# A change to a kernel

A Trainium2 kernel in raw Bass. Each change is traced through the code before it is run; then its result is given, and at the end why.

## The inputs

The reference program's inputs, by name, type and shape:

~~~text
x: float32 [8, 128, 256]
ctx_512: float32 [8, 128, 64]
L0_attn_Wq: float32 [256, 256]
L0_attn_bq: float32 [256]
L0_attn_Wk: float32 [256, 256]
L0_attn_bk: float32 [256]
L0_attn_Wv: float32 [256, 256]
L0_attn_bv: float32 [256]
L0_attn_Wo: float32 [256, 256]
L0_attn_bo: float32 [256]
L0_ffn_gate_w: float32 [8, 256]
L0_ffn_W: float32 [256, 256]
L0_ffn_atoms: float32 [64, 2048]
L0_ffn_expert_atom_weights: float32 [8, 64]
L0_ffn_importance: float32 [8, 2048]
L0_ffn_mask_idx: int32 [2048]
L1_attn_Wq: float32 [256, 256]
L1_attn_Wk: float32 [64, 256]
L1_attn_Wv: float32 [64, 256]
L1_attn_Wo: float32 [256, 256]
L1_xattn_Wq: float32 [256, 256]
L1_xattn_Wkv_expand: float32 [512, 64]
L1_xattn_Wout: float32 [256, 256]
L1_ffn_gate_w: float32 [256, 32]
L1_ffn_w_gate: float32 [32, 256, 176]
L1_ffn_w_up: float32 [32, 256, 176]
L1_ffn_w_down: float32 [32, 176, 256]
L1_ffn_sw_gate: float32 [256, 352]
L1_ffn_sw_up: float32 [256, 352]
L1_ffn_sw_down: float32 [352, 256]
~~~

## The kernel

This version passes the check below. Parts that the changes do not touch are left out, as marked.

~~~python
from contextlib import ExitStack
import numpy as np
import concourse.bass as bass
from concourse import mybir
F32 = mybir.dt.float32
F32R = mybir.dt.float32r
BF16 = mybir.dt.bfloat16
I32 = mybir.dt.int32
U32 = mybir.dt.uint32
ALU = mybir.AluOpType
ACT = mybir.ActivationFunctionType
AX = mybir.AxisListType
B, S, D = 8, 128, 256
KT = D // 128
# ... lines 15 to 31 left out
COL = 32
class Cfg:
# ... lines 34 to 41 left out
    def values(self, vaug):
        if self.wide:
            return vaug[:, 0:16 * COL].rearrange("p (h r) -> p h r", r=COL)[:, :, 0:self.d + 1]
        halves = vaug[:, 0:2 * (4 * COL + COL // 2)].rearrange("p (s z) -> p s z", s=2)
        return halves[:, :, 0:4 * COL].rearrange("p s (m r) -> p s m r", r=COL)[:, :, :, 0:self.d + 1]
# ... lines 47 to 50 left out
    def stationary(self, vaug, kv):
        at = kv * COL if self.wide else kv // 4 * (4 * COL + COL // 2) + kv % 4 * COL - kv // 4 * (COL // 2)
        return vaug[:, at:at + COL]
# ... lines 54 to 72 left out
def attention(nc, cfgs, T, F):
    V = B * len(cfgs)
    FFN_AT, FFN_HOSTS = 2 * B, B // 2
# ... lines 76 to 78 left out
    before = [sum(n[:v]) for v in range(V + 1)]
    place = [v if v < FFN_AT else v + FFN_HOSTS for v in range(V)]
    at_place = {p: v for v, p in enumerate(place)}
    def unit(w):
        return at_place.get(w, -1)
# ... lines 84 to 87 left out
    def expert_bank(t, q):
        return T.STB[q % 2] if t == 0 else (T.PV, T.STB[0], T.STB[1])[(4 * (t - 1) + q) % 3]
# ... lines 90 to 93 left out
    def tile_of(w, c):
        return 2 * (w - FFN_AT) + c // 2 if FFN_AT <= w < FFN_AT + FFN_HOSTS else None
# ... lines 96 to 104 left out
    with Stage(nc, "at") as stage, ExitStack() as ctx:
# ... lines 106 to 114 left out
        k_ready = sem("k_ready")
        v_ready = sem("v_ready")
        v_cleared = sem("v_cleared")
        v_ones = sem("v_ones")
        s_done = sem("s_done")
        max_done = sem("max_done")
        nm_hi = sem("nm_hi")
        nm_split = sem("nm_split")
        nmt_done = sem("nmt_done")
        nm_copied = sem("nm_copied")
        st_done = sem("st_done")
        exp_done = sem("exp_done")
        pv_done = sem("pv_done")
        pvs_copied = sem("pvs_copied")
        pvt_done = sem("pvt_done")
        rec_done = sem("rec_done")
        att_ready = sem("att_ready")
        at_done = sem("at_done")
        at_copied = sem("at_copied")
        out_done = sem("out_done")
        bias_done = sem("bias_done")
        res_done = sem("res_done")
        stat_done = sem("stat_done")
        aggr_done = sem("aggr_done")
        var_done = sem("var_done")
        rstd_done = sem("rstd_done")
        ln_done = sem("ln_done")
        placed = sem("placed")
        rope_a = sem("rope_a")
        table_back = sem("table_back")
        first_loaded = sem("first_loaded")
        second_loaded = sem("second_loaded")
        third_loaded = sem("third_loaded")
        sparse_loaded = sem("sparse_loaded")
        cleared = sem("cleared")
        zeroed = sem("zeroed")
        v = sem("v")
        eaw_done = sem("eaw_done")
        eaw_on_pe = sem("eaw_on_pe")
        eq_ready = sem("eq_ready")
        eq_used = sem("eq_used")
        columns_ready = sem("columns_ready")
        b_k_ready = sem("b_k_ready")
        m_ready = sem("m_ready")
        f_xt_done = sem("f_xt_done")
        f_xt_copied = sem("f_xt_copied")
        base_done = sem("base_done")
        base_used = sem("base_used")
        pair_done = sem("pair_done")
        added = sem("added")
        f_step = sem("f_step")
        f_stat = sem("f_stat")
        f_normed = sem("f_normed")
        weight_exp = sem("weight_exp")
        f_var_done = sem("f_var_done")
        f_rstd_done = sem("f_rstd_done")
        block = ctx.enter_context(nc.Block())
        PA, PB, M, PV = T.PA, T.PB, T.M, T.PV
        ST = NS // 128
        EQUAL_AT, PER = B + 1, 3
# ... lines 175 to 180 stand in the diff
        def s_pair(w, c):
            nxt, soon = unit(w + 1), unit(w + 2)
            if c == hosted(w) - 1 and has(soon):
                return soon, 0
            if has(nxt) and c + 1 < n[nxt]:
                return nxt, c + 1
            return None
        def t_pair(w, c):
            v = unit(w)
            return (v, c) if has(v) and c < n[v] else None
        def previous(w, c):
            if c == 0:
                return t_pair(w - 1, hosted(w - 1) - 1)
            return t_pair(w, c - 1)
        def vaug(v):
            return (T.vaug_wide if own[v].wide else T.vaug)[v % 3]
        @block.sync
        def _(sp):
            for dst, src in first:
                sp.dma_start(dst, src).then_inc(first_loaded, 16)
            for dst, src in third:
                sp.dma_start(dst, src).then_inc(third_loaded, 16)
            for dst, src in sparse:
                sp.dma_start(dst, src).then_inc(sparse_loaded, 16)
            sp.wait_ge(cleared, 1)
            for j in range(KT):
                sp.dma_start(F.table[j * 128 * 256:(j + 1) * 128 * 256, :].rearrange("(p r) e -> p (r e)", p=128),
                             F.m_re[:, j, :]).then_inc(zeroed, 16)
            later = later_loads(T.arrays, T)
            for dst, src in later:
                sp.dma_start(dst, src).then_inc(T.later_loaded, 16)
            T.later_count = 16 * len(later)
            sp.wait_ge(T.low_cleared, 1)
            sp.wait_ge(placed, ST * 16)
            for j in range(KT):
                sp.dma_start(F.m_re[:, j, :], F.table[j * 128 * 256:(j + 1) * 128 * 256, :]
                             .rearrange("(p r) e -> p (r e)", p=128)).then_inc(table_back, 16)
            T.low_count = load_units(T.arrays, T, range(LOW), sp, T.low_loaded)
        @block.tensor
        def _(pe):
            def transpose_x(m):
                if not (has(m) and own[m].project):
                    return
                if m > 0:
                    pe.wait_ge(q_ready, m)
                    pe.wait_ge(v_ready, m)
                else:
                    pe.wait_ge(first_loaded, 16 * len(first))
                if m == 1:
                    pe.wait_ge(third_loaded, 16 * len(third))
                if own[m] is ATTN1:
                    pe.wait_ge(f_normed, m - FFN_AT + 1)
                elif m >= B:
                    pe.wait_ge(ln_done, m - B + 1)
                pe.sem_inc(T.passed, 1)
                for j in range(KT):
                    last = pe.transpose(PA[:, j * 128:(j + 1) * 128], T.x_all[:, m % B, j * 128:(j + 1) * 128], T.ident[:])
                if not own[m].own_kv:
                    last = pe.transpose(PA[0:CTX, 256:384], T.c_all[:, m % B, :], T.ident[:])
                last.then_inc(xt_done, 1)
            def project(m):
# ... lines 242 to 248 left out
                if cfg is ATTN1:
# ... lines 250 to 254 left out
                wq = T.a0_wqk if cfg is ATTN0 else T.x1_wq
# ... lines 256 to 258 left out
                for a in range(2):
                    if cfg is ATTN0:
# ... lines 261 to 267 left out
            def project_v(m):
# ... lines 269 to 273 left out
                if own[m] is ATTN0:
# ... lines 275 to 279 left out
            def transpose_qk(m):
# ... lines 281 to 292 left out
                for g in range(4):
                    pe.transpose(PA[:, g * 128:(g + 1) * 128], T.qs[m % 3][:, g, :], T.ident[:])
                pe.transpose(PB[:, 0:128], T.qs[m % 3][:, 4, :], T.ident[:]).then_inc(t2_done, 1)
# ... lines 296 to 306 left out
            def scores_t(v, c, u, r, e):
# ... lines 308 to 313 left out
                elif r == 0 and e == 0:
# ... lines 315 to 328 left out
            def fill(w, c):
                s, t = s_pair(w, c), t_pair(w, c)
                if s:
                    v, i = s
                    p = before[v] + i
                    if i == 0:
                        pe.wait_ge(q_ready, v + 1)
                        pe.wait_ge(k_ready, v + 1)
                    for u in range(2):
                        if p > 0:
                            pe.wait_ge(max_done, 2 * (p - 1) + u + 1)
                        if own[v].causal:
                            mask(SB[u], u, (T.mask_qk, 0, 128), (T.mask_qk, 0, 64), 64)
                if t:
                    v, i = t
                    p = before[v] + i
                    if i == 0:
                        pe.wait_ge(nm_copied, v + 1)
                        if v == FFN_AT:
                            pe.wait_ge(added, B * E0)
                    for u in range(2):
                        if p > 0:
                            pe.wait_ge(exp_done, 2 * (p - 1) + u + 1)
                        if own[v].causal:
                            mask(STB[u], u, (T.mask_kq, 64, 128), (T.mask_kq, 0, 128), 0)
                for r in range(2):
                    if s:
                        for u in range(2):
                            last = scores(*s, u, r)
                            if r == 1:
                                last.then_inc(s_done, 1)
                    if t:
                        for e in range(2):
                            for u in range(2):
                                last = scores_t(*t, u, r, e)
                                if last:
                                    last.then_inc(st_done, 1)
                if t and own[t[0]].wide:
                    for slot in range(4):
                        for u in range(2):
                            last = subtract_max(*t, u, slot)
                            if slot == 3:
                                last.then_inc(st_done, 1)
            def transpose_maxima(m):
                if not has(m):
                    return
                if own[m].wide:
                    pe.wait_ge(nm_split, nth(m, wide))
                else:
                    pe.wait_ge(max_done, 2 * before[m + 1])
                pe.wait_ge(k_ready, len([p for p in place if p <= place[m] + 1]))
                if own[m].wide:
                    pe.transpose(PB[:, 0:128], T.nm[:, :].bitcast(F32), T.ident[:]).then_inc(nmt_done, 1)
                    return
                for g in range(4):
                    last = pe.transpose(PB[:, g * 128:(g + 1) * 128], T.qs[m % 3][:, g, :], T.ident[:])
                last.then_inc(nmt_done, 1)
            def values(pair):
                if not pair:
                    return
                v, c = pair
                cfg, t = own[v], before[v] + c
# ... lines 391 to 397 stand in the diff
                        if cfg.wide:
                            u, kv, slot, first = x // 2, 8 * r + 4 * c + x, 2 * r + x % 2, c == 0 and r == 0
                            quarter, at = kv % 4, kv // 4
                        else:
                            u, kv, slot, first = r, 4 * (c % 2) + 2 * r + c // 2, x, c == 0 and r == 0
                            quarter, at = x, kv % 4
                        last = pe.matmul(PV[quarter * COL:(quarter + 1) * COL, at * 128:(at + 1) * 128], cfg.stationary(vaug(v), kv),
                                         T.pt[2 * (t % 2) + u][:, slot * 128:(slot + 1) * 128], start=first, stop=c == n[v] - 1, skip_group_check=True)
                last.then_inc(pv_done, 1)
            def transpose_pv(m):
# ... lines 408 to 415 stand in the diff
                    return
                pe.wait_ge(att_ready, m + 1)
                if m > 0:
                    pe.wait_ge(res_done, m)
                else:
                    pe.wait_ge(v, 7)
                for j in range(KT):
                    last = pe.transpose(M[:, j * 128:(j + 1) * 128], T.att[:, j * 128:(j + 1) * 128], T.ident[:])
                last.then_inc(at_done, 1)
            def project_out(m):
                if not (has(m) and own[m].out):
                    return
                pe.wait_ge(at_copied, nth(m, with_out))
                for j in range(KT):
                    last = pe.matmul(M[:, 0:256], T.atT[:, j * 128:(j + 1) * 128], T.wo[own[m].name][:, j, :],
                                     start=(j == 0), stop=(j == KT - 1))
                last.then_inc(out_done, 1)
            def transpose_atoms():
                pe.wait_ge(v, 3)
                pe.transpose(M[0:ATOMS, 384:384 + E0], F.eaw[:], T.ident[0:E0, 0:E0]).then_inc(eaw_on_pe, 1)
            def expert_atoms():
                pe.wait_ge(v, 4)
                for t in range(ST):
                    last = pe.matmul(M[:, 384 + t * E0:384 + (t + 1) * E0], F.atoms[:, t * 128:(t + 1) * 128], F.eawT[:],
                                     start=True, stop=True)
                last.then_inc(eaw_on_pe, 1)
            def add_equal(t):
                if t == 0:
                    pe.wait_ge(v, 12)
                    pe.wait_ge(res_done, B)
                pe.wait_ge(eq_ready, t + 1)
                for u in range(ST):
                    last = pe.matmul(M[:, u * 24:(u + 1) * 24], F.eq[t % EQ][:, u * 128:(u + 1) * 128],
                                     F.w3[:, t, :], start=(t == 0 and u == 0), stop=(t == ST - 1), skip_group_check=True)
                last.then_inc(eq_used, 1)
            def ffn_transpose(t):
                if t == B:
                    return
# ... lines 454 to 459 stand in the diff
            def ffn_base(t):
                if t == B:
                    return
                if t == 0:
                    pe.wait_ge(T.later_loaded, T.later_count)
                pe.wait_ge(f_xt_copied, t + 1)
                for j in range(KT):
                    last = pe.matmul(M[:, 0:264], F.xT[t % 2][:, j * 128:(j + 1) * 128], T.f0_wg[:, j, :],
                                     start=(j == 0), stop=(j == KT - 1))
                last.then_inc(base_done, 1)
            def ffn_pair(t, q):
                p = 4 * t + q
                if p == 0:
                    pe.wait_ge(exp_done, 2 * before[FFN_AT])
                    pe.wait_ge(m_ready, 2)
                if p == 4:
                    pe.wait_ge(att_ready, FFN_AT)
                elif p >= 2:
                    pe.wait_ge(added, emptied(t, q))
                for j in range(KT):
                    last = pe.matmul(expert_bank(t, q)[:, :], F.xT[t % 2][:, j * 128:(j + 1) * 128], F.m[:, j, 2 * q:2 * q + 2, :],
                                     start=(j == 0), stop=(j == KT - 1))
                last.then_inc(pair_done, 1)
            def ffn(w, c):
                t = tile_of(w, c)
                if w == FFN_AT - 1 and c == 2:
                    ffn_transpose(0)
                elif w == FFN_AT - 1 and c == 3:
                    ffn_base(0)
                elif t is not None and c % 2 == 0:
                    ffn_pair(t, 0)
                    ffn_pair(t, 1)
                    ffn_transpose(t + 1)
                elif t is not None:
                    ffn_pair(t, 2)
# ... lines 495 to 501 stand in the diff
                    project(unit(w + 2))
                    transpose_qk(unit(w + 2))
                    values(previous(w, c))
                    project_v(unit(w + 2))
                    transpose_pv(unit(w - 1))
                elif count == 2:
                    transpose_att(unit(w - 1))
                    values(previous(w, c))
                    transpose_maxima(unit(w + 1))
                    transpose_x(unit(w + 3))
                    project_out(unit(w - 1))
                elif c == 0:
# ... lines 514 to 519 stand in the diff
                elif c == 2:
                    values(previous(w, c))
                    transpose_att(unit(w - 1))
                else:
                    project_out(unit(w - 1))
                    values(previous(w, c))
                    transpose_maxima(unit(w + 1))
                    transpose_x(unit(w + 3))
                ffn(w, c)
                if (w, c) == (-1, 1):
                    transpose_atoms()
                if (w, c) == (0, 1):
                    expert_atoms()
                for t in range(PER * (cycle(w, c) - 1), PER * cycle(w, c)):
                    if 0 <= t < ST:
                        add_equal(t)
        @block.scalar
        def _(act):
            def copy_xt(m):
                if not (has(m) and own[m].project):
                    return
                act.wait_ge(xt_done, nth(m, projected))
                last = act.activation(T.xT[:, 0:256], PA[:, 0:256], ACT.Copy)
                if not own[m].own_kv:
                    last = act.activation(T.xT[0:CTX, 256:384], PA[0:CTX, 256:384], ACT.Copy)
                last.then_inc(xt_copied, 1)
            def copy_q(m, wide):
                if not has(m) or own[m] is ATTN0 or own[m].wide != wide:
                    return
                if wide:
                    act.wait_ge(proj_done, nth(m, projected))
                else:
                    act.wait_ge(t2_done, nth(m, narrow))
                width = 256 if wide else 512
                act.activation(T.qT[m % 3][:, 0:width], PA[:, 0:width], ACT.Copy).then_inc(q_ready, 1)
            def copy_v(m, cfgs):
                if not has(m) or own[m] not in cfgs:
                    return
                if m % B < 3:
                    act.wait_ge(v_ones, 6)
                if own[m] is CROSS1:
                    act.wait_ge(vproj_done, nth(m, projected_v))
                    v = PA[:, 0:256]
                elif own[m] is ATTN1:
                    act.wait_ge(proj_done, nth(m, projected))
                    v = PB[:, 0:64]
                else:
                    if m % B >= 3:
                        act.wait_ge(pv_done, before[m - 2])
                    v = T.c_all[:, m % B, :]
                act.activation(own[m].values(vaug(m))[..., 0:own[m].d], own[m].kv_heads(v), ACT.Copy).then_inc(v_ready, 1)
            def exponentials(pair):
                if not pair:
                    return
                v, c = pair
                t = before[v] + c
                if t >= 2:
                    act.wait_ge(pv_done, t - 1)
                for u in range(2):
                    act.wait_ge(st_done, 2 * t + u + 1)
                    act.activation(T.pt[2 * (t % 2) + u][:, :], STB[u][:, :], ACT.Exp, scale=own[v].scale).then_inc(exp_done, 1)
            def copy_pv(m):
# ... lines 582 to 584 left out
                act.activation(T.pvs[:, :], PV[:, :], ACT.Copy).then_inc(pvs_copied, 1)
# ... lines 586 to 593 left out
            def copy_att(m):
# ... lines 595 to 597 left out
                act.activation(T.atT[:], M[:, 0:256], ACT.Copy).then_inc(at_copied, 1)
            def ffn_xt(t):
# ... lines 600 to 606 left out
                act.activation(F.xT[t % 2][:], M[:, 0:256], ACT.Copy).then_inc(f_xt_copied, 1)
# ... lines 608 to 612 left out
            def ffn(w, c):
                t = tile_of(w, c)
                if w == FFN_AT - 1 and c == 3:
                    ffn_xt(0)
                elif t == 0 and c == 0:
                    ffn_weight(0)
                elif t is not None and c % 2 == 1:
# ... lines 620 to 623 left out
            for w, c, count in hosts:
                exponentials(t_pair(w, c))
                ffn(w, c)
                if count == 2 and c == 0:
# ... lines 628 to 631 left out
                elif count == 2:
# ... lines 633 to 635 left out
                elif c == 0:
# ... lines 637 to 639 left out
                elif c == 1:
                    copy_q(unit(w + 2), False)
                    copy_v(unit(w + 2), (CROSS1,))
                elif c == 2:
# ... lines 644 to 652 left out
        def _(dve):
            def rope(m):
                if not has(m) or own[m] is not ATTN1:
# ... lines 656 to 667 left out
                dve.wait_ge(rope_a, (m - FFN_AT + 1) * 3)
# ... lines 669 to 672 left out
            def queries(m):
                if not has(m) or own[m] is not ATTN0:
                    return
                dve.wait_ge(proj_done, m + 1)
                dve.tensor_tensor(T.qT[m % 3][:, 0:256].rearrange("p (a q) -> p a q", a=2), PA[:, 0:256].rearrange("p (a q) -> p a q", a=2),
                                  T.b_q[:].unsqueeze(2).broadcast_to([128, 2, 128]), ALU.add).then_inc(q_ready, 1)
            def keys(m, wide):
                if not has(m) or own[m].wide != wide:
                    return
                if not wide:
                    dve.wait_ge(t2_done, nth(m, narrow))
                    dve.tensor_tensor(T.kk[m % 3][:, :].rearrange("p (e k) -> p e k", e=4), PB[:, 0:128].unsqueeze(1).broadcast_to([128, 4, 128]),
                                      T.kinds[:, 2:6].unsqueeze(2).broadcast_to([128, 4, 128]), ALU.mult).then_inc(k_ready, 1)
                    return
                dve.wait_ge(proj_done, nth(m, projected))
                out = T.kk[m % 3][:, :].rearrange("p (a e k) -> p a e k", a=2, e=2)
                k = PB[:, 0:256].rearrange("p (a k) -> p a k", a=2)
                if own[m] is ATTN0:
                    for e in range(2):
                        last = dve.scalar_tensor_tensor(out[:, :, e, :], k, T.kinds[:, e:e + 1], T.b_k[:, e, :].unsqueeze(2).broadcast_to([128, 2, 128]),
                                                        ALU.mult, ALU.add)
                    last.then_inc(k_ready, 1)
                else:
                    shape = [128, 2, 2, 128]
                    dve.tensor_tensor(out, k.unsqueeze(2).broadcast_to(shape), T.kinds[:, 0:2].unsqueeze(1).unsqueeze(3).broadcast_to(shape),
                                      ALU.mult).then_inc(k_ready, 1)
            def value_rows(m):
                if not has(m) or own[m] is not ATTN0:
                    return
                if m < 3:
                    dve.wait_ge(v_ones, 6)
                if m == 0:
                    dve.wait_ge(second_loaded, 16 * len(second))
                dve.wait_ge(vproj_done, m + 1)
                dve.tensor_tensor(own[m].values(vaug(m))[..., 0:own[m].d], own[m].kv_heads(PA[:, 0:256]), own[m].kv_heads(T.b_v[:]), ALU.add).then_inc(v_ready, 1)
            def maxima(pair):
                if not pair:
                    return
                v, c = pair
                for u in range(2):
                    dve.wait_ge(s_done, 2 * (before[v] + c) + u + 1)
                    j = 2 * (c % 2) + u
                    if own[v].wide:
                        at = 4 * (c // 2)
                        dve.tensor_reduce(T.nmf[v % 2][:, j, at:at + 4], SB[u][:, :].rearrange("p (h k) -> p h k", h=4),
                                          AX.X, ALU.max, negate=True).then_inc(max_done, 1)
                    else:
                        g = 2 * (c // 2)
                        dve.tensor_reduce(T.qs[v % 3][:, g:g + 2, 32 * j + 16:32 * j + 18], SB[u][:, :].rearrange("p (g e k) -> p g e k", g=2, e=2),
                                          AX.X, ALU.max, negate=True).then_inc(max_done, 1)
            def split_maxima(m):
                if not has(m) or not own[m].wide:
                    return
                heads = own[m].maxima
                nm = T.nm[:, :].rearrange("p (j r) -> p j r", j=4)
                dve.wait_ge(max_done, 2 * before[m + 1])
                if m > 0:
                    dve.wait_ge(nmt_done, m)
                dve.tensor_copy(nm[:, :, 0:heads], T.nmf[m % 2][:, :, 0:heads]).then_inc(nm_hi, 1)
                dve.wait_ge(nm_hi, nth(m, wide))
                dve.tensor_tensor(nm[:, :, heads:2 * heads], T.nmf[m % 2][:, :, 0:heads], nm[:, :, 0:heads].bitcast(F32), ALU.subtract).then_inc(nm_split, 1)
            def normalise(m):
                if not has(m):
                    return
# ... lines 737 to 748 stand in the diff
                dve.reciprocal(rec, pv[..., d]).then_inc(rec_done, 1)
                dve.wait_ge(rec_done, m + 1)
                if m > 0:
                    if own[m - 1].out:
                        dve.wait_ge(at_done, nth(m - 1, with_out))
                    else:
                        dve.wait_ge(res_done, m)
                dve.tensor_tensor(att, pv[..., 0:d], rec.unsqueeze(len(shape) - 1).broadcast_to(shape), ALU.mult).then_inc(att_ready, 1)
            def residual(m):
                if not has(m):
                    return
                x = T.x_all[:, m % B, :]
                if m > 0:
                    wait_apart(T, dve, ln_done, m)
                if own[m].out:
                    if own[m].bias:
                        if m == 0:
                            dve.wait_ge(third_loaded, 16 * len(third))
                        dve.tensor_tensor(T.xb[:], x, T.b_o[:], ALU.add).then_inc(bias_done, 1)
                        dve.wait_ge(bias_done, nth(m, biased))
                        x = T.xb[:]
                    dve.wait_ge(out_done, nth(m, with_out))
                    dve.tensor_tensor(T.res[:], M[:, 0:256], x, ALU.add).then_inc(res_done, 1)
                else:
                    dve.wait_ge(att_ready, m + 1)
                    dve.tensor_tensor(T.res[:], T.att[:], x, ALU.add).then_inc(res_done, 1)
                dve.wait_ge(res_done, m + 1)
                dve.bn_stats(T.stats[:], T.res[:]).then_inc(stat_done, 1)
                wait_apart(T, dve, stat_done, m + 1)
                dve.bn_aggr(T.mv[:], T.stats[:]).then_inc(aggr_done, 1)
                dve.wait_ge(aggr_done, m + 1)
                dve.tensor_scalar(T.vare[:], T.mv[:, 1:2], EPS, None, ALU.add).then_inc(var_done, 1)
            def norm(m):
                if not has(m):
                    return
                dve.wait_ge(rstd_done, m + 1)
                dve.tensor_scalar(T.x_all[:, m % B, :], T.res[:], T.mv[:, 0:1], T.rstd[:], ALU.subtract, ALU.mult).then_inc(ln_done, 1)
            def choose(t):
                def after(k):
                    dve.wait_ge(f_step, t * STEPS + k)
                dve.wait_ge(base_done, t + 1)
                dve.tensor_scalar(F.logit[:], M[:, 256:264], -50.0, 50.0, ALU.max, ALU.min).then_inc(f_step, 1)
                wait_apart(T, dve, f_step, t * STEPS + 1)
                dve.max(F.top[:], F.logit[:]).then_inc(f_step, 1)
                after(2)
                dve.tensor_tensor(F.wdiff[:], F.top[:, 1:2], F.top[:, 0:1], ALU.subtract).then_inc(f_step, 1)
                dve.max_index(F.topi[:], F.top[:], F.logit[:]).then_inc(f_step, 1)
                after(4)
                dve.tensor_copy(F.topf[:], F.topi[:]).then_inc(f_step, 1)
                dve.wait_ge(weight_exp, t + 1)
                dve.tensor_scalar(F.p1[:], F.wexp[:], 1.0, None, ALU.add).then_inc(f_step, 1)
                after(6)
                dve.reciprocal(F.p0[:], F.p1[:]).then_inc(f_step, 1)
                after(7)
                dve.tensor_tensor(F.p1[:], F.p0[:], F.wexp[:], ALU.mult).then_inc(f_step, 1)
                dve.tensor_scalar(F.rw[t % 2][:], T.iota[:, 0:E0], F.topf[:, 0:1], F.p0[:], ALU.is_equal, ALU.mult).then_inc(f_step, 1)
                after(9)
                dve.tensor_scalar(F.rw1[:], T.iota[:, 0:E0], F.topf[:, 1:2], F.p1[:], ALU.is_equal, ALU.mult).then_inc(f_step, 1)
                after(10)
                dve.tensor_tensor(F.rw[t % 2][:], F.rw[t % 2][:], F.rw1[:], ALU.add).then_inc(f_step, 1)
            def ffn_start(t):
                dve.tensor_tensor(F.acc[t % 2][:, 0, :], M[:, 0:256], T.x_all[:, t, :], ALU.add).then_inc(base_used, 1)
# ... lines 811 to 831 left out
            def ffn(w, c):
                t = tile_of(w, c)
                if w == FFN_AT - 1 and c == 3:
# ... lines 835 to 837 left out
                elif t is not None and c % 2 == 0:
# ... lines 839 to 847 left out
                elif t is not None:
# ... lines 849 to 854 left out
                        ffn_add(t, e)
                    ffn_stats(t)
                elif w == FFN_AT + FFN_HOSTS and c == 0:
                    ffn_norm(B - 1)
            def equal_places(t):
                if t == 0:
                    dve.wait_ge(columns_ready, 2)
                if t >= EQ:
                    dve.wait_ge(eq_used, t - EQ + 1)
                dve.tensor_scalar(F.eq[t % EQ][:], F.idx16, F.col_f[:, t:t + 1], None, ALU.is_equal).then_inc(eq_ready, 1)
            def atom_weights():
                dve.wait_ge(sparse_loaded, 16 * len(sparse))
                dve.tensor_reduce(F.eawmax[:], F.eaw[:], AX.X, ALU.max, negate=True).then_inc(v, 1)
                dve.tensor_copy(F.col_f[:], F.idx_col[:]).then_inc(columns_ready, 1)
                dve.tensor_copy(F.idx16, F.idx_row[:]).then_inc(columns_ready, 1)
            def normal_weights():
                dve.wait_ge(eaw_done, 1)
                dve.reciprocal(F.eawsum[:], F.eawsum[:]).then_inc(v, 1)
                dve.wait_ge(v, 2)
                dve.tensor_scalar(F.eaw[:], F.eaw[:], F.eawsum[:], None, ALU.mult).then_inc(v, 1)
            def atom_columns():
                dve.wait_ge(eaw_on_pe, 1)
                dve.tensor_copy(F.eawT[:], M[0:ATOMS, 384:384 + E0]).then_inc(v, 1)
                dve.wait_ge(eaw_done, 2)
                dve.tensor_scalar(F.imp[:], F.imp[:], 1.0, None, ALU.add).then_inc(v, 1)
                dve.wait_ge(v, 5)
                dve.reciprocal(F.imp[:], F.imp[:]).then_inc(v, 1)
            def entry_values():
                dve.wait_ge(v, 6)
                dve.wait_ge(eaw_on_pe, 2)
                dve.tensor_tensor(F.imp[:], M[:, 384:384 + ST * E0], F.imp[:], ALU.mult).then_inc(v, 1)
                imp = F.imp[:].rearrange("p (t e) -> p t e", e=E0)
                steps = 7
                for part in range(3):
                    dve.wait_ge(v, steps)
                    dve.tensor_copy(F.w3[:, :, part * 8:(part + 1) * 8], imp).then_inc(v, 1)
                    steps += 1
                    if part < 2:
                        dve.wait_ge(v, steps)
                        dve.tensor_tensor(imp, imp, F.w3[:, :, part * 8:(part + 1) * 8], ALU.subtract).then_inc(v, 1)
                        steps += 1
            def entry_sums():
                dve.tensor_scalar(F.pos_hi[:], F.idx_col[:], D - 1, 8, ALU.bitwise_and, ALU.logical_shift_left).then_inc(v, 1)
                dve.tensor_scalar(F.pos[:], F.idx_col[:], 8, None, ALU.logical_shift_right).then_inc(v, 1)
                dve.wait_ge(v, 14)
                dve.tensor_tensor(F.pos[:], F.pos[:], F.pos_hi[:], ALU.bitwise_or).then_inc(v, 1)
                dve.wait_ge(eq_used, ST)
                c = M[:, 0:ST * 24].rearrange("p (t s e) -> p t s e", s=3, e=E0)
                dve.tensor_copy(F.sum8[:], c[:, :, 2, :]).then_inc(v, 1)
                for part, n in ((1, 16), (0, 17)):
                    dve.wait_ge(v, n)
                    dve.tensor_tensor(F.sum8[:], c[:, :, part, :], F.sum8[:], ALU.add).then_inc(v, 1)
            dve.memset(T.nm[:].bitcast(F32), 0.0)
            dve.memset(T.half[:], -0.5)
            dve.memset(T.ones_bf[:], 1.0)
            dve.wait_ge(first_loaded, 16 * len(first))
            dve.tensor_copy(T.ident_bf[:], T.ident[:])
            dve.tensor_tensor(T.b_k[:], T.b_kk[:].unsqueeze(1).broadcast_to([128, 2, 2]), T.kinds[:, 0:2].unsqueeze(2).broadcast_to([128, 2, 2]), ALU.mult).then_inc(b_k_ready, 1)
            dve.tensor_copy(T.sel[:], T.rounds[:].unsqueeze(2).broadcast_to([128, 4, 128]))
            for i, m in enumerate((T.mask_qk, T.mask_kq)):
                dve.tensor_copy(m[:].rearrange("p (h k) -> p h k", h=4),
# ... lines 916 to 924 stand in the diff
                    norm(unit(w - 2))
                    rope(unit(w + 2))
                    queries(unit(w + 2))
                    keys(unit(w + 2), True)
                if count == 2 and c == 0:
                    keys(unit(w + 2), False)
                    value_rows(unit(w + 2))
                    normalise(unit(w - 1))
                if count == 4 and c == 1:
                    keys(unit(w + 2), False)
                    value_rows(unit(w + 2))
                if c == count - 1:
                    residual(unit(w - 1))
                ffn(w, c)
                if (w, c) == (-1, 0):
                    atom_weights()
                if (w, c) == (-1, 1):
                    normal_weights()
                if (w, c) == (0, 0):
                    atom_columns()
                if (w, c) == (1, 0):
                    entry_values()
                for t in range(PER * cycle(w, c), PER * cycle(w, c) + PER):
                    if 0 <= t < ST:
                        equal_places(t)
                if cycle(w, c) == 7:
                    entry_sums()
            dve.tensor_copy(T.before_bf[:], T.before[:])
            dve.tensor_copy(T.columns_bf[:], T.columns[:])
        @block.gpsimd
        def _(pool):
            def stage_qk(m):
                if not has(m) or own[m] is not CROSS0:
                    return
                pool.wait_ge(ln_done, m - B + 1)
                if m - B >= 3:
                    pool.wait_ge(nmt_done, m - 2)
                out = T.qs[m % 3][:, 0:4, :].rearrange("p g (j z) -> p g j z", z=32)
                x = T.x_all[:, m % B, :].rearrange("p (j e g d) -> p g j e d", j=4, e=2, g=4)
                for e in range(2):
                    pool.tensor_copy(out[:, :, :, 8 * e:8 * e + 8], x[:, :, :, e, :])
                pool.tensor_copy(T.qs[m % 3][:, 4, :].rearrange("p (j z) -> p j z", z=32)[:, :, 0:16],
                                 T.c_all[:, m % B, :].rearrange("p (j z) -> p j z", z=16)).then_inc(staged, 1)
            def rstd(m):
                if not has(m):
                    return
                pool.wait_ge(var_done, m + 1)
                if m > 0:
                    pool.wait_ge(ln_done, m)
                pool.tensor_tensor(T.rstd[:], T.vare[:], T.half[:], ALU.pow).then_inc(rstd_done, 1)
            def place_entries(t):
                if not 0 <= t < ST:
                    return
                if t == 0:
                    pool.wait_ge(v, sparse_done)
                    pool.wait_ge(zeroed, 16 * KT)
                else:
                    wait_apart(T, pool, placed, t * 16)
                pool.indirect_dma_start(F.table[:, :], bass.IndirectOffsetOnAxis(ap=F.pos[:, t:t + 1], axis=0),
                                        F.sum8[:, t, :], None).then_inc(placed, 16)
# ... lines 985 to 1001 left out
            for w, c, count in hosts:
                if c == 0:
                    stage_qk(unit(w + 3))
                if c == count - 1:
# ... lines 1006 to 1008 left out
                if t is not None and c % 2 == 1:
# ... lines 1010 to 1048 left out
def route(nc, a, T, G, banks):
    with Stage(nc, "r") as stage, ExitStack() as ctx:
# ... lines 1051 to 1097 left out
        def _(pe):
            for t in range(B):
                if t >= 2:
                    pe.wait_ge(xt_copied, t - 1)
                for j in range(KT):
                    last = pe.transpose(tr[t % 2][:, j * 128:(j + 1) * 128], T.x_all[:, t, j * 128:(j + 1) * 128], T.ident[:])
# ... lines 1104 to 1117 left out
            def transpose_h(v):
# ... lines 1119 to 1121 left out
                for j in range(2):
                    last = pe.transpose(tr[v % 2][0:MH, j * 128:(j + 1) * 128], G.h[v % 2][:, j * MH:(j + 1) * MH], T.ident[:])
# ... lines 1124 to 1163 left out
            for i in range(GROUPS_OF_SUBS):
                last = pe.matmul(table[0:1, i * 128:(i + 1) * 128], G.number[:, i:i + 1], T.ident[:], start=True, stop=True)
# ... lines 1166 to 1195 left out
        def _(dve):
# ... lines 1197 to 1236 left out
            then(dve.tensor_reduce(G.count[:], in_tile.rearrange("p t e -> p e t"), AX.X, ALU.add))
            then(dve.tensor_scalar(G.count_i[:], G.count[:], float(SROWS - 1), None, ALU.add))
            then(dve.tensor_scalar(G.count_i[:], G.count_i[:], -SROWS, None, ALU.bitwise_and))
            dve.tensor_copy(G.upto[0][:, 16:48], G.count_i[:])
            then(dve.tensor_copy(G.count[:], G.count_i[:]))
# ... lines 1242 to 1251 left out
            then(dve.tensor_tensor(G.start[:, 0, :], upto, G.count[:], ALU.subtract))
# ... lines 1253 to 1287 left out
def load_units(a, T, units, eng, sem):
    lo, hi = max(units.start - 2, 0), units.stop - 2
    at, end = lo + 2, hi + 2
    count = 2 * KT + hi - lo
    for u in range(units.start, 2):
# ... lines 1293 to 1296 left out
        count += 3
# ... lines 1298 to 1303 left out
    return 16 * count
def experts(nc, a, T, G, banks):
    with Stage(nc, "e") as stage, ExitStack() as ctx:
# ... lines 1307 to 1347 left out
        def _(pe):
# ... lines 1349 to 1352 left out
            def step(c):
                load_unit(c + 3)
                n = c + 2
                if has(n):
# ... lines 1357 to 1359 left out
                    for j in range(KT):
                        last = pe.transpose(trx[n % 2][:, j * 128:(j + 1) * 128], G.xg[n % 4][:, j * 128:(j + 1) * 128], T.ident[:])
# ... lines 1362 to 1375 left out
                if has(n):
# ... lines 1377 to 1379 left out
                    for j in range(2):
                        last = pe.transpose(trh[n % 2][0:MH, j * 128:(j + 1) * 128], G.h[n % 2][:, j * MH:(j + 1) * MH], T.ident[:])
# ... lines 1382 to 1446 left out
def combine(nc, T, G, out, banks):
    ON_PE = (1, 2, 4, 5, 7)
    with Stage(nc, "c") as stage, ExitStack() as ctx:
# ... lines 1450 to 1476 left out
        def _(act):
            for i, t in enumerate(ON_PE):
                for k in range(TOP):
                    act.activation(G.diag[:, i, k, :], T.ident[:], ACT.Copy, scale=G.w[:, t, k:k + 1]).then_inc(diag_ready, 1)
        @block.tensor
        def _(pe):
            for t in ON_PE:
                pe.matmul(total(t), T.ident[:], T.x_all[:, t, :], start=True, stop=False, skip_group_check=True)
# ... lines 1485 to 1566 left out
def decoder(nc, a, out):
    with ExitStack() as ctx:
        T, F, G = Tensors(), Tensors(), Tensors()
        banks = [ctx.enter_context(nc.psum_tensor(f"bank{i}", [128, 512], F32)) for i in range(8)]
        T.SB, T.STB, T.PV, T.PA, T.PB, T.M = banks[0:2], banks[2:4], banks[4], banks[5], banks[6], banks[7]
# ... lines 1572 to 1576 left out
        T.wgu = units("wgu", [128, UNITS, KT, 2 * MI])
        middle = units.at
        T.wd = units("wd", [128, UNITS, 2, D])
        T.x_all = keep("x_all", [128, B, D])
        T.packed = keep("packed", [128, 398])
        T.ident = T.packed[:, 0:128]
        T.half = keep("half", [128, 1])
        T.iota = keep("iota", [128, E1])
        T.lower = keep("lower", [128, GROUPS * GROUPS])
        T.row, T.columns_bf = keep("row", [128, 2]), keep("columns_bf", [128, 128], BF16)
        T.spare = keep("spare", [128, SLOTS])
        T.before_bf, T.ones_bf = keep("before_bf", [128, 128], BF16), keep("ones_bf", [128, 128], BF16)
        T.f1_gate = keep("f1_gate", [128, KT, E1])
        T.rstd, T.vare = keep("rstd", [128, 1]), keep("vare", [128, 1])
        T.stats, T.mv = keep("stats", [128, 6]), keep("mv", [128, 2])
# ... lines 1592 to 1605 left out
        G.before, G.tied = keep("g_before", [128, B, GROUPS, GROUPS]), keep("g_tied", [128, B, GROUPS, GROUPS])
        G.top, G.topi, G.topf = keep("g_top", [128, B, 8]), keep("g_topi", [128, B, 8], U32), keep("g_topf", [128, B, 8])
        G.total = keep("g_total", [128, B])
        G.count, G.count_i, G.passed = keep("g_count", [128, E1]), keep("g_count_i", [128, E1], I32), keep("g_passed", [128, GROUPS_OF_SUBS, E1])
# ... lines 1610 to 1614 left out
        G.unit = keep("g_unit", [1, SLOTS * SHARE], I32)
# ... lines 1616 to 1626 left out
        last = Memory(nc, end - weights, end)
# ... lines 1628 to 1634 left out
        T.before, T.columns = early("before", [128, 128]), early("columns", [128, 128])
        T.masks, T.kinds, T.rope = T.packed[:, 128:384], T.packed[:, 384:390], early("rope", [128, 16])
        T.rounds, T.sel = T.packed[:, 390:394], early("sel", [128, 4, 128], F32R)
        T.c_all = early("c_all", [128, B, CTX])
        T.ident_bf = early("ident_bf", [128, 128], BF16)
        T.mask_qk, T.mask_kq = early("mask_qk", [128, 512], BF16), early("mask_kq", [128, 512], BF16)
        T.b_q, T.b_kk = T.packed[:, 394:396], T.packed[:, 396:398]
        T.b_k, T.b_v, T.b_o = early("b_k", [128, 2, 2]), early("b_v", [128, 256]), early("b_o", [128, 256])
        T.a0_wqk, T.a0_wv, T.a0_wo = early("a0_wqk", [128, KT, 512]), early("a0_wv", [128, KT, 256]), early("a0_wo", [128, KT, 256])
        T.a1_wqkv, T.a1_wo = early("a1_wqkv", [128, KT, 384]), early("a1_wo", [128, KT, 256])
        T.x1_wq, T.x1_wkv, T.x1_wo = early("x1_wq", [128, KT, 256]), early("x1_wkv", [CTX, 512]), early("x1_wo", [128, KT, 256])
        T.wo = {"a0": T.a0_wo, "a1": T.a1_wo, "x1": T.x1_wo}
        T.f0_wg = early("f0_wg", [128, KT, 264])
        T.nm, T.nmf = at("nm", [128, 128], F32R), [at(f"nmf{i}", [128, 4, 8]) for i in range(2)]
        T.qT, T.kk = ([at(f"{n}{i}", [128, 512]) for i in range(3)] for n in ("qT", "kk"))
        T.nm1 = at("nm1", [128, 128], F32R)
        T.qs = [place(f"qs{i}", [128, 5, 128]) for i, place in enumerate((at, at, early))]
        T.pt = [at(f"pt{i}", [128, 512]) for i in range(4)]
        T.vaug_wide = [at(f"vaug_wide{i}", [128, 16 * COL]) for i in range(3)]
        T.vaug = [at(f"vaug{i}", [128, 2 * (4 * COL + COL // 2)]) for i in range(3)]
        T.pvs = at("pvs", [128, 512])
        T.xT = at("xT", [128, 384])
        T.att, T.atT, T.rec, T.res, T.xb = at("att", [128, D]), at("atT", [128, D]), at("rec", [128, 32]), at("res", [128, D]), at("xb", [128, D])
# ... lines 1658 to 1662 left out
        T.rope_a, T.rope_b = own("rope_a", [128, 320]), own("rope_b", [128, 320])
# ... lines 1664 to 1678 left out
        T.arrays = a
        T.passed, T.later_loaded, T.low_loaded, T.low_cleared, T.high_loaded, T.high_cleared = (
            ctx.enter_context(nc.semaphore(n)) for n in ("passed", "later_loaded", "low_loaded", "low_cleared", "high_loaded", "high_cleared"))
# ... lines 1682 to 1685 left out
def constants():
# ... lines 1687 to 1697 left out
    return {"ident": np.eye(128, dtype=np.float32), "masks": masks, "kinds": kinds,
# ... lines 1699 to 1706 left out
def layout(inputs):
# ... lines 1708 to 1717 left out
    a["packed"] = np.concatenate([a.pop("ident"), a.pop("masks"), a.pop("kinds"), a.pop("rounds"), a.pop("L0_attn_bq"), a.pop("L0_attn_bk")], 1)
# ... lines 1719 to 1728 left out
~~~

## The check

Each version is built for the chip and then run in the instruction-level simulator with its race detector on. The run must end, and the outputs must be finite and agree with the reference within bounds. A version can fail by a data race, a semaphore race, a deadlock, NaN or inf, wrong values, a read of memory that it has not written, or a refusal by the build. The simulator fills memory that was never written with NaN and refuses most reads of bytes that still belong to an earlier tile.

## Change 1, to the kernel above

~~~diff
--- before.py
+++ after.py
@@ -175,6 +175,8 @@
         first, second, third = first_loads(T.arrays, T), second_loads(T.arrays, T), third_loads(T.arrays, T)
         sparse = sparse_loads(T.arrays, F)
         sparse_done = 18
+        def turned(m):
+            return T.M if B + 2 <= m < FFN_AT - 1 else T.PV
         def cycle(w, c):
             return 4 * (w - EQUAL_AT) + c
         SB, STB = T.SB, T.STB
@@ -391,7 +393,9 @@
                 pe.wait_ge(exp_done, 2 * t + 2)
                 if c == 0:
                     pe.wait_ge(v_ready, v + 1)
-                    if v > 0:
+                    if v > 0 and turned(v - 1) is M:
+                        pe.wait_ge(pvs_copied, v)
+                    elif v > 0:
                         pe.wait_ge(att_ready, v)
                 for r in range(2):
                     for x in range(4):
@@ -408,8 +412,11 @@
                 if not has(m):
                     return
                 wait_apart(T, pe, pvs_copied, m + 1)
+                if turned(m) is M:
+                    pe.wait_ge(v, sparse_done)
+                    pe.wait_ge(att_ready, m)
                 for j in range(4):
-                    last = pe.transpose(PV[:, j * 128:(j + 1) * 128], T.pvs[:, j * 128:(j + 1) * 128], T.ident[:])
+                    last = pe.transpose(turned(m)[:, j * 128:(j + 1) * 128], T.pvs[:, j * 128:(j + 1) * 128], T.ident[:])
                 last.then_inc(pvt_done, 1)
             def transpose_att(m):
                 if not (has(m) and own[m].out):
@@ -454,6 +461,8 @@
                 pe.wait_ge(ln_done, B + t + 1)
                 if t > 0:
                     pe.wait_ge(base_used, t)
+                else:
+                    pe.wait_ge(att_ready, FFN_AT - 1)
                 for j in range(KT):
                     last = pe.transpose(M[:, j * 128:(j + 1) * 128], T.x_all[:, t, j * 128:(j + 1) * 128], T.ident[:])
                 last.then_inc(f_xt_done, 1)
@@ -495,7 +504,7 @@
                     ffn_base(t + 1)
                     ffn_pair(t, 3)
             for w, c, count in hosts:
-                if count == 4 and c == 1:
+                if count == 4 and c == 1 and turned(unit(w - 1)) is PV:
                     transpose_pv(unit(w - 1))
                 fill(w, c)
                 if count == 2 and c == 0:
@@ -514,6 +523,8 @@
                     values(previous(w, c))
                     project(unit(w + 2))
                 elif c == 1:
+                    if turned(unit(w - 1)) is M:
+                        transpose_pv(unit(w - 1))
                     transpose_qk(unit(w + 2))
                     project_v(unit(w + 2))
                     values(previous(w, c))
@@ -737,12 +748,12 @@
                 d = own[m].d
                 dve.wait_ge(pvt_done, m + 1)
                 if own[m].wide:
-                    pv = PV[:, :].rearrange("p (h e) -> p h e", e=COL)
+                    pv = turned(m)[:, :].rearrange("p (h e) -> p h e", e=COL)
                     att = T.att[:, :].rearrange("p (h e) -> p h e", e=d)
                     rec = T.rec[:, 0:16]
                     shape = [128, 16, d]
                 else:
-                    pv = PV[:, :].rearrange("p (h s e) -> p h s e", s=2, e=COL // 2)
+                    pv = turned(m)[:, :].rearrange("p (h s e) -> p h s e", s=2, e=COL // 2)
                     att = T.att[:, :].rearrange("p (s h e) -> p h s e", s=2, e=d)
                     rec = T.rec[:, 0:32].rearrange("p (h s) -> p h s", s=2)
                     shape = [128, 16, 2, d]
@@ -916,9 +927,11 @@
                                 T.masks[:, i * 128:(i + 1) * 128].unsqueeze(1).broadcast_to([128, 4, 128]))
             dve.wait_ge(b_k_ready, 1)
             for w, c, count in hosts:
-                if count == 4 and c == 1:
+                if count == 4 and c == 1 and turned(unit(w - 1)) is PV:
                     normalise(unit(w - 1))
                 maxima(s_pair(w, c))
+                if count == 4 and c == 1 and turned(unit(w - 1)) is T.M:
+                    normalise(unit(w - 1))
                 if c == count - 2:
                     split_maxima(unit(w + 1))
                 if c == 0:
~~~

### Trace

**Step 1. Hunks in order.**
- `turned(m)`: T.M for units 10 to 14 (B = 8, FFN_AT = 16), otherwise T.PV.
- `values`: the c == 0 wait becomes `pvs_copied` v when unit v-1 is turned in M, otherwise `att_ready` v.
- `transpose_pv`: M cases wait on `v` 18 and `att_ready` m; the target is `turned(m)`.
- `ffn_transpose(0)`: new wait `att_ready` 15.
- PE loop, two hunks: the PV case stays before `fill`; the M case runs after it, ahead of `transpose_qk`.
- `normalise`: reads `turned(m)`.
- DVE loop: the M case moves behind `maxima`.

**Step 2. Names and operands.** Could `v` or `M` be the wrong object? `transpose_pv(m)` has no local `v`, so `v` is the semaphore `sem("v")`. `values` has a local `v` (a unit number) and uses it only in `turned(v - 1)` and counts. `M` comes from `PA, PB, M, PV = T.PA, T.PB, T.M, T.PV`, the same object as T.M, so `is M` holds. Unit -1 gives PV, and both functions return on `not has(m)`. Both banks are `[128, 512]` F32, so the transposes are legal PE writes to PSUM and DVE reads one PSUM operand.

**Step 3. Is every unit turned exactly once?** For units 10 to 14 the host is w = 11 to 15. These are narrow units with pairs up to c = 3, hence count 4. At w = 11, c = 1, the pre-`fill` branch is skipped and the `elif c == 1` branch runs. Unit 9 (w = 10) and unit 15 (w = 16, an FFN host) take the PV branch. At w = 17 to 20 `unit(w - 1)` is -1. DVE uses the complementary pair of tests. No unit is missed or repeated, and `pvt_done` reaches m + 1 in unit order.

**Step 4. First M transpose against the sparse accumulation.** `add_equal` fills M[:, 0:ST*24] from w = 9, and `entry_sums` reads it at cycle 7, that is (10, 3). Counting `v`: eawmax 1, reciprocal 2, eaw 3, eawT 4, imp 5, reciprocal 6, product 7, three copies and two subtractions 12, pos_hi and pos 14, or 15, sum8 copy 16, two adds 18. So 18 is the last increment and follows the last M read. `entry_sums` itself waits `eq_used` ST, so the matmuls are finished too. ST*24 must fit 512, so ST is at most 21; the last `add_equal` falls by cycle 7, before (11, 1) in PE order. The wait on 18 therefore needs nothing issued later on PE.

**Step 5. Later M transposes.** Unit 11 at (12, 1) waits `att_ready` 11, which is `normalise(10)`. That function waits `rec_done` before its product, so both M reads are complete when `att_ready` fires. Unit 14 waits `att_ready` 14, `normalise(13)`. PE writes and DVE reads of M never overlap: the reader waits `pvt_done` m + 1, posted by the fourth transpose, and the Trainium skill (TensorE page) says matmuls complete in program order. All four transposes cover 512 columns, so `normalise` reads nothing stale.

**Step 6. Other users of M in w = 11 to 15.** CROSS0 goes through the branch `T.att[:]` plus x in `residual`, if it has no `out`; the Cfg lines are left out, but T.wo has only a0, a1 and x1, so indexing `T.wo[own[m].name]` points to no output projection there. `copy_att` and `project_out` then do not touch M for these units. The remaining user is the FFN: `ffn_transpose(0)` at (15, 2) after unit 14 was put in M at (15, 1). Its new wait is `att_ready` FFN_AT - 1 = 15, the increment of `normalise(14)`. ACT's `ffn_xt(0)` and the later FFN reads come behind `f_xt_done`. Without that wait this would collide; with it, M changes hands cleanly.

**Step 7. PV reuse with the weaker wait.** `values` for v = 10 sees turned(9) = PV and waits `att_ready` 10. For v = 11 it waits `pvs_copied` 11, the ACT copy of unit 10 out of PV. That copy is the only reader, since `normalise(10)` reads M. For v = 15 it waits `pvs_copied` 15; for v = 16 (place 20) turned(15) is PV, so `att_ready` 16. In the FFN, `expert_bank` may use PV from p = 4, waiting `att_ready` FFN_AT = 16, `normalise(15)`. All PV readers are ordered.

Does accumulation in PV depend on the removed transposes? Narrow `first` is true at c == 0, r == 0 for x = 0 to 3, quarters 0 to 3, clearing each quadrant of the bank. Columns 2r + c//2 reached later find clear bits and overwrite, as the PSUM page of the Trainium skill describes. No dependence.

**Step 8. T.pvs.** Formerly `values(v)` waited for `att_ready`, hence for the transposes reading T.pvs, before `pv_done` let ACT overwrite T.pvs. Now? The waits of `copy_pv` are left out. If it waits `pv_done` alone, the order still holds: at (w, 1) the transposes of unit w-1 precede `values(previous(w, 1))` on PE, and unit w's `pv_done` comes from later matmuls that complete after them. If it also waits `pvt_done`, the same holds more directly.

**Step 9. Deadlock.** Trip (11, 1). PE: `fill` needs `max_done` and `exp_done` of earlier pairs; then `transpose_pv(10)` needs `pvs_copied` 11, `v` 18, `att_ready` 10. DVE: `maxima(s_pair)` needs `s_done` from that `fill`, then `normalise(10)` needs `pvt_done` 11, which PE posts next. PE's `transpose_qk(13)` follows; DVE's `keys(13)` waits on it after `normalise`. ACT's copy of unit 10 was formerly needed before `fill(11, 1)`, so it stands ahead of anything depending on that `fill`. Had `transpose_pv` stayed before `fill` or `normalise` before `maxima`, the order would also be consistent. Trip (15, 1): `s_pair` is None since unit(16) is -1, so DVE goes straight to `normalise(14)`, whose `res_done` 14 came from (14, 3). Then PE at (15, 2) gets `att_ready` 15. No cycle.

**Step 10. Lost transitive order.** The dropped `att_ready` also implied that DVE had done `norm` and earlier work. Later PE readers wait for themselves: `transpose_x` on `f_normed` or `ln_done`, `ffn_transpose` on `ln_done`, `fill` on `q_ready`, `k_ready` and `max_done`, `transpose_maxima` on `max_done` or `nm_split`. DVE's T.rec and T.att order is within its own `rec_done`, `att_ready` and `res_done` waits. The waits of `transpose_qk` and `project_v` are left out; they come before `values` in the c == 1 branch, so the `values` wait of the same trip never covered them.

**Step 11. Semaphores.** `pvs_copied`, `att_ready` and `v` each show increments from one engine only, and are monotone, with no clears printed. A count cannot be met by a different increment.

**Step 12. Weighing.** No fault was found. The riskiest access is `ffn_transpose(0)` writing M right after unit 14's turned values; `pe.wait_ge(att_ready, FFN_AT - 1)` closes it. For the first use, `pe.wait_ge(v, sparse_done)` closes the sparse sums. The remaining doubt lies in the left-out waits of `copy_pv` and `transpose_qk`. The forecast is that the version passes.

Verdict before the run: it passes the check (chance of passing: 88 in 100).

### Result

The version passed the check. It also gave the right result on a Trainium2 chip.

## Why change 1 passed

A near version failed with a data race:

~~~text
PsumBankConflict: PSUM bank conflict (core 0): PE WRITE(bank7) and the earlier DVE READ(bank7) both use PSUM bank 7, partitions 0-31, and nothing orders them: the earlier instruction is DVE instruction #304 and engine PE is only synchronized with DVE instructions through #297.
Prior Instruction I-6218 : DVE TensorTensor wait:S[at_res_done]>=14 out=[dt.float32@att_173_set:[[256, 128], [8, 16], [128, 2], [1, 8]]] in=[dt.float32@bank7_set:[[512, 128], [16, 32], [1, 8]], dt.float32@rec_175_set:[[32, 128], [1, 32], [0, 8]]] op=AluOpType.mult  update:S[at_att_ready]++1
[cut]
~~~

From that version to this one:

~~~diff
--- before.py
+++ after.py
@@ -462,4 +462,6 @@
                 if t > 0:
                     pe.wait_ge(base_used, t)
+                else:
+                    pe.wait_ge(att_ready, FFN_AT - 1)
                 for j in range(KT):
                     last = pe.transpose(M[:, j * 128:(j + 1) * 128], T.x_all[:, t, j * 128:(j + 1) * 128], T.ident[:])
~~~

Bank 7 is `T.M`. Under `turned(m)` it holds the turned values of units 10 to 14, and in the last of these trips it passes to the FFN. At (15, 1) PE turns unit 14 into `M` and DVE reads it in `normalise(14)`. At (15, 2) PE issues `ffn_transpose(0)`, which writes `M`. Its older wait, `ln_done` at B + 1 = 9, says nothing about unit 14. The line that keeps this right is `pe.wait_ge(att_ready, FFN_AT - 1)`: 15 is the value posted by the final multiply of `normalise(14)`.

The near version lacks only that `else` branch. Its earlier instruction is a DVE TensorTensor multiply that waits for `at_res_done` 14, reads bank7 and posts `at_att_ready`, which is `normalise(14)`. PE is synchronised with DVE only through #297, while the read is #304. The PE writer's id is cut from the message; `ffn_transpose(0)` is the likely one, since the added wait stands there.

The deciding rule is the message's: two engines in one PSUM bank on partitions 0-31 must be ordered. The Trainium skill's PSUM page agrees and describes the same clash as a hardware error.

The trace in hindsight. The forecast was right. Step 6 decided it: it takes the handover of `M` from unit 14 to `ffn_transpose(0)`, finds the wait of 15, and says that without it the accesses would collide, as the near run shows. Step 2 words one point too narrowly: `values` also uses its local `v` in `own[v]` and `vaug(v)`, always as a unit number. Recounted: `v` ends at 18, (10, 3) is cycle 7, and `normalise(14)` posts `att_ready` 15.

Step 6 inferred from `T.wo` that CROSS0 has no `out`. The message's wait on `at_res_done` 14 supports this, since it is the branch taken when `own[m - 1].out` is false. Step 8 rested on the left-out waits of `copy_pv`, and step 10 partly on those of `transpose_qk` and `project_v`. The pass and the right result on the chip settle these doubts for this version.

To carry over. When a change makes a PSUM bank serve a second purpose, find the first write of the bank's next user on another engine and check that it is ordered after the last new reader, here by the wait for `att_ready` 15.
